# A change to a kernel

A Trainium2 kernel in raw Bass. Each change is traced through the code before it is run; then its result is given, and at the end why.

## The inputs

From the reference program:

~~~python
kernel_name = 'mk_macaron_d2_jaxref_r8_58c84e'
~~~

The reference program's inputs, by name, type and shape:

~~~text
L0_attn_x: float32 [32, 256, 128]
L0_attn_W_qkv: float32 [384, 128]
L0_attn_b_qkv: float32 [384]
L0_ffn_router_w: float32 [128, 8]
L0_ffn_w1: float32 [8, 128, 512]
L0_ffn_b1: float32 [8, 512]
L0_ffn_w2: float32 [8, 512, 128]
L0_ffn_b2: float32 [8, 128]
L0_ffn_gamma: float32 [8, 128]
L0_ffn_beta: float32 [8, 128]
L1_attn_w_q: float32 [128, 1024]
L1_attn_w_k: float32 [128, 1024]
L1_attn_w_v: float32 [128, 1024]
L1_attn_w_o: float32 [1024, 128]
L1_attn_rel_bias_table: float32 [32, 16]
L1_ffn_w_gate: float32 [352, 128]
L1_ffn_w_up: float32 [352, 128]
L1_ffn_w_down: float32 [128, 352]
~~~

## The kernel

This version passes the check below. Parts that the changes do not touch are left out, as marked.

~~~python
from contextlib import ExitStack
import numpy as np
import concourse.bass as bass
import concourse.mybir as mybir
F32 = mybir.dt.float32
F16 = mybir.dt.float16
I32 = mybir.dt.int32
U32 = mybir.dt.uint32
ALU = mybir.AluOpType
ACT = mybir.ActivationFunctionType
AX = mybir.AxisListType
P = 128
D = 128
SEQ = 256
BATCH = 32
TOKENS = BATCH * SEQ
TILES = TOKENS // P
GT = 4
GROUPS = TILES // GT
GN = GT * P
SEQ_TILES = SEQ // P
GROUP_SEQS = GN // SEQ
# ... lines 23 to 25 left out
class Memory:
    def __init__(self, nc, stack, prefix, clears=True):
        self.nc, self.stack, self.prefix = nc, stack, prefix
# ... lines 29 to 38 left out
    def sb(self, name, shape, dtype=F32):
        return self.stack.enter_context(self.nc.sbuf_tensor(self.prefix + name, shape, dtype))
    def ps(self, name, shape, dtype=F32):
        return self.stack.enter_context(self.nc.psum_tensor(self.prefix + name, shape, dtype))
    def sem(self, name):
        self.sems.append(self.stack.enter_context(self.nc.semaphore(self.prefix + name)))
        return self.sems[-1]
class Chain:
    def __init__(self, eng, sem):
        self.eng, self.sem, self.n = eng, sem, 0
# ... lines 49 to 51 left out
    def link(self, ins):
        self.n += 1
        ins.then_inc(self.sem, 1)
        self.eng.wait_ge(self.sem, self.n)
# ... lines 56 to 62 left out
def rsqrt(v, chain, y, var, t):
    rsqrt_guess(v, chain, y, var, t)
    for _ in range(NEWTON_STEPS):
        newton_step(v, chain, y, var, t)
class LayerNorm:
    def __init__(self, mem, rows, eps):
        self.rows, self.eps = rows, eps
        self.stats = mem.sb("ln_stats", [P, rows, 6])
        self.mv = mem.sb("ln_mean_var", [P, rows, 2])
        self.var = mem.sb("ln_var", [P, rows])
        self.tmp = mem.sb("ln_tmp", [P, rows])
        self.rstd = mem.sb("ln_rstd", [P, rows])
    PARTS = 2 + NEWTON_STEPS
    def statistics(self, v, chain, x, first_part=0):
# ... lines 77 to 95 left out
    def normalise(self, v, z, x):
        for r in range(self.rows):
            ins = v.tensor_scalar(z(r), x(r), self.mv[:, r, 0:1], self.rstd[:, r:r + 1], ALU.subtract, ALU.mult)
        return ins
def loop_groups(eng, first, last, body):
    if last > first:
        with eng.Fori(first, last) as i:
            body(i)
def there(i, n):
    return not isinstance(i, int) or 0 <= i + n < GROUPS
# ... lines 106 to 111 left out
def decay_attention(nc, name, x_res, ident, wqkv_dram, bqk_dram, bv_dram, decay_dram, combine):
    with ExitStack() as stack:
# ... lines 114 to 124 left out
        ln = LayerNorm(m, GT, 1e-5)
# ... lines 126 to 133 left out
        o_ps = m.ps("o_ps", [P, GT, D])
        loaded = m.sem("loaded")
        link = m.sem("link")
        stats_ready, z_ready = m.sem("stats_ready"), m.sem("z_ready")
        z_turned = m.sem("z_turned")
# ... lines 139 to 143 left out
        o_free = m.sem("o_free")
# ... lines 145 to 187 left out
        def _(act):
            def normalise(i):
                act.wait_ge(stats_ready, i + 1)
                if there(i, -1):
                    act.wait_ge(z_turned, i)
                for r in range(GT):
                    ins = act.activation(z[:, r:r + 1, :], x_res[:, bass.ds(i * GT + r, 1), :], ACT.Identity,
                                         bias=shift[:, r:r + 1], scale=ln.rstd[:, r:r + 1])
                ins.then_inc(z_ready, 1)
# ... lines 197 to 223 left out
        def _(pe):
            def turn(i):
                pe.wait_ge(z_ready, i + 1)
                if there(i, -1):
                    pe.wait_ge(zT_ready, i)
                for r in range(GT):
                    ins = pe.transpose(z_ps[:, r * P:(r + 1) * P], z[:, r, :], ident[:])
                ins.then_inc(z_turned, 1)
# ... lines 232 to 270 left out
EXPERTS = 8
D_FF = 512
CHUNKS = D_FF // P
TOP_K = 2
EXPERT_Z_SCALE = 2.0 ** 8
W1_SCALE = 2.0 ** 6
BLOCK_TILES = 2
BLOCK_ROWS = BLOCK_TILES * P
REGION = TOKENS + BLOCK_ROWS
ROW = D + 1
STEP = 8
STEPS = TILES // STEP
SET = 2
SET_TILES = SET * BLOCK_TILES
SETS = -(-(TOKENS * TOP_K // BLOCK_ROWS + EXPERTS - 1) // (2 * SET)) * 2
BLOCKS = SETS * SET
EMPTY_BLOCKS = BLOCKS - TOKENS * TOP_K // BLOCK_ROWS
EMPTY_START = EXPERTS * REGION
# ... lines 289 to 294 stand in the diff
def moe(nc, name, x_res, ident, a, dram_rows, dram_results, routes, top):
    with ExitStack() as stack:
        m = Memory(nc, stack, name)
        w = {key: m.sb(key, shape, dtype) for key, shape, dtype in (
            ("w1_high", [P, EXPERTS, CHUNKS, P], F16),
# ... lines 300 to 306 stand in the diff
        scattered, returned = ([top.sem(f"{name}{key}{b}") for b in range(2)] for key in ("scattered", "returned"))
        route_tokens(nc, name + "r_", x_res, ident, a, w, dram_rows, scattered)
        run_experts(nc, name + "e_", ident, w, dram_rows, dram_results, returned)
        return Combine(x_res, routes, dram_results)
def route_tokens(nc, name, x_res, ident, a, w, dram_rows, scattered):
    with ExitStack() as stack:
        m = Memory(nc, stack, name)
# ... lines 314 to 319 left out
        before = m.sb("before", [P, P], F16)
# ... lines 321 to 340 left out
        ln = LayerNorm(m, STEP, 1e-5)
# ... lines 342 to 351 left out
        t_ps = [m.ps(f"t_ps{b}", [P, GN]) for b in range(2)]
# ... lines 353 to 355 left out
        loaded, link = m.sem("loaded"), m.sem("link")
        stats_ready, z_ready, z_turned, zT_ready = m.sem("stats_ready"), m.sem("z_ready"), m.sem("z_turned"), m.sem("zT_ready")
# ... lines 358 to 360 left out
        carried = m.sem("carried")
        before_ready, z_doubled = m.sem("before_ready"), m.sem("z_doubled")
        weights_loaded = m.sem("weights_loaded")
        block = stack.enter_context(nc.Block())
        FIRST_LOADS = 16 * 6
        def step_pairs(eng, pair, behind_first=None):
# ... lines 367 to 369 left out
            loop_groups(eng, 1, STEPS // 2 - 1, pair)
            pair(STEPS // 2 - 1)
        def behind(j, s, n):
            return not isinstance(j, int) or 0 <= 2 * j + s + n < STEPS
        @block.sync
        def _(sp):
            sp.dma_start(router[:], a["router"]).then_inc(loaded, 16)
            sp.dma_start(expert_ids[:], a["expert_ids"].partition_broadcast(P)).then_inc(loaded, 16)
            sp.dma_start(region_start[:], a["region_start"].partition_broadcast(P)).then_inc(loaded, 16)
            sp.dma_start(before_f32[:], a["before"]).then_inc(loaded, 16)
            sp.dma_start(block_ids[:], a["block_ids"]).then_inc(loaded, 16)
            sp.dma_start(slots_f32[:], a["slots"]).then_inc(loaded, 16)
# ... lines 382 to 389 stand in the diff
                sp.dma_start(dram_rows[bass.ds(at, BLOCK_ROWS), :].rearrange("(t p) d -> p t d", p=P),
                             zeros[:, e * BLOCK_TILES:(e + 1) * BLOCK_TILES, :]).then_inc(padded, 16)
            sp.dma_start(dram_rows[EMPTY_START:EMPTY_START + EMPTY_BLOCKS * BLOCK_ROWS, :].rearrange("(t p) d -> p t d", p=P),
                         zeros[:, EXPERTS * BLOCK_TILES:SPARE_TILES, :]).then_inc(padded, 16)
            sp.wait_ge(padded, 16 * (EXPERTS + 1))
        @block.vector
        def _(v):
            chain = Chain(v, link)
            def statistics(i, first):
                ln.statistics_part(v, chain, lambda r: x_res[:, i * STEP + r, :], 0)
                if not first:
                    v.wait_ge(z_ready, i)
                ln.statistics(v, chain, None, first_part=1)
                v.scalar_tensor_tensor(shift[:], ln.mv[:, :, 0], -1.0, ln.rstd[:], ALU.mult, ALU.mult).then_inc(stats_ready, 1)
            def choose(j, s):
                i = j * 2 + s
                tiles = bass.ds(i * STEP, STEP)
# ... lines 407 to 413 left out
                v.tensor_tensor(spread[:, tiles], top[:, :, 1], top[:, :, 0], ALU.subtract).then_inc(spread_ready, 1)
# ... lines 415 to 420 left out
                v.tensor_tensor(both[:], hot[:, tiles, 0, :], hot[:, tiles, 1, :], ALU.add).then_inc(both_ready, 1)
# ... lines 422 to 432 left out
            def pair(j):
                chain.restart()
                for s in range(2):
                    if behind(j, s, 1):
                        statistics(j * 2 + s + 1, False)
                    choose(j, s)
# ... lines 439 to 480 left out
        def _(act):
            def normalise(j, s):
                i = j * 2 + s
                act.wait_ge(stats_ready, i + 1)
                if behind(j, s, -2):
                    act.wait_ge(scattered[s], j * SCATTERS)
                for r in range(STEP):
                    ins = act.activation(z[s][:, r:r + 1, 0, 0:D], x_res[:, bass.ds(i * STEP + r, 1), :], ACT.Identity,
                                         bias=shift[:, r:r + 1], scale=ln.rstd[:, r:r + 1])
                ins.then_inc(z_ready, 1)
            def second_copy(s):
                act.activation(z[s][:, :, 1, 0:D], z[s][:, :, 0, 0:D], ACT.Copy).then_inc(z_doubled, 1)
            def turned(i):
                for half in range(2):
                    act.wait_ge(z_turned, i * 2 + (half + 1))
                    act.activation(zT[:, half * GN:(half + 1) * GN], t_ps[half][:], ACT.Copy).then_inc(zT_ready, 1)
            def pair(j):
                for s in range(2):
                    normalise(j, s)
                    turned(j * 2 + s)
# ... lines 501 to 507 stand in the diff
                    act.activation(w["w1_high"][:, e, :, :], w1[:, e, :, :], ACT.Copy, scale=W1_SCALE).then_inc(w1_ready, 1)
            step_pairs(act, pair, keep_high_w1)
            act.wait_ge(spread_ready, STEPS)
            act.activation(tanh[:], spread[:], ACT.Tanh, scale=0.5).then_inc(tanh_ready, 1)
        @block.tensor
        def _(pe):
            def turn_and_route(j, s):
                i = j * 2 + s
                pe.wait_ge(z_ready, i + 1)
                for half in range(2):
                    for r in range(GT):
                        ins = pe.transpose(t_ps[half][:, r * P:(r + 1) * P], z[s][:, half * GT + r, 0, 0:D], ident[:])
                    ins.then_inc(z_turned, 1)
# ... lines 521 to 534 left out
            def pair(j):
                for s in range(2):
                    turn_and_route(j, s)
                    count_before(j * 2 + s)
# ... lines 539 to 542 left out
        def _(pool):
            def pair(j):
                for s in range(2):
                    pool.wait_ge(target_ready, j * 2 + (s + 1))
                    pool.sem_inc(carried, 1)
                    pool.wait_ge(z_doubled, j * 2 + (s + 1))
                    pool.sem_inc(carried, 1)
                    for r in range(STEP):
                        for k in range(TOP_K):
                            pool.indirect_dma_start(dram_rows, bass.IndirectOffsetOnAxis(ap=target[s][:, r, k:k + 1], axis=0),
                                                    z[s][:, r, k, :], None).then_inc(scattered[s], 16)
            step_pairs(pool, pair)
            pool.wait_ge(scattered[0], STEPS // 2 * SCATTERS)
            pool.wait_ge(scattered[1], STEPS // 2 * SCATTERS)
# ... lines 557 to 566 stand in the diff
        res = [m.sb(f"res{b}", [P, SET_TILES, D]) for b in range(2)]
        scaled = [m.sb(f"scaled{b}", [P, SET_TILES, D]) for b in range(2)]
        result = [m.sb(f"result{b}", [P, SET_TILES, D]) for b in range(2)]
        ln = LayerNorm(m, 2 * SET_TILES, 1e-6)
        t_ps = [m.ps(f"t_ps{b}", [P, BLOCK_ROWS]) for b in range(SET)]
# ... lines 572 to 578 stand in the diff
        carried = m.sem("carried")
        block = stack.enter_context(nc.Block())
# ... lines 581 to 610 stand in the diff
                    sp.dma_start(affine[q][:, b, :, :], w["affine"][:, bass.ds(e, 1), :, :].rearrange("p e a d -> p (e a) d"))\
                        .then_inc(affine_loaded[q], 16)
# ... lines 613 to 645 stand in the diff
                for half in range(HALVES):
                    if not (early(n, 1) and b == 0):
                        pe.wait_ge(h_ready, (n * SET + b) * HALVES + (half + 1 - HALVES))
                    for c in range(half * 2, half * 2 + 2):
                        high = w["w1_high"][:, bass.ds(e, 1), c, :].rearrange("p e f -> p (e f)")
                        low = w["w1_low"][:, bass.ds(e, 1), c, :].rearrange("p e f -> p (e f)")
                        pe.matmul(h_ps[half][:, c % 2, :], high, zT_high[:, b, :], start=True, stop=False)
                        pe.matmul(h_ps[half][:, c % 2, :], high, zT_low[:, b, :], start=False, stop=False)
                        ins = pe.matmul(h_ps[half][:, c % 2, :], low, zT_high[:, b, :], start=False, stop=True)
                    ins.then_inc(h_done, 1)
            def down(n, s, b, e):
                pe.wait_ge(h_ready, (n * SET + b) * HALVES + HALVES)
                if b == 0 and not early(n, 2):
                    pe.wait_ge(o_free, n - 1)
                for t in range(BLOCK_TILES):
                    for c in range(CHUNKS):
                        ins = pe.matmul(o_ps[s][:, b * BLOCK_TILES + t, :], hT[:, b, c, t * P:(t + 1) * P],
                                        w["w2"][:, bass.ds(e, 1), c, :].rearrange("p e d -> p (e d)"),
# ... lines 664 to 689 stand in the diff
                act.wait_ge(z_turned, n * SET + (b + 1))
                if not early(n, 1):
                    act.wait_ge(h_done, (n * SET + (b + 1 - SET)) * HALVES)
                act.activation(zT_high[:, b, :], t_ps[b][:], ACT.Copy, scale=EXPERT_Z_SCALE).then_inc(high_ready, 1)
            def hidden(n, b):
                e = expert(act, n, b)
                for half in range(HALVES):
                    act.wait_ge(h_done, (n * SET + b) * HALVES + (half + 1))
                    for c in range(half * 2, half * 2 + 2):
# ... lines 699 to 711 stand in the diff
                keep_high(0, b)
# ... lines 713 to 719 stand in the diff
            def keep_low(n, b):
# ... lines 721 to 731 stand in the diff
                chain.link(ins)
# ... lines 733 to 751 stand in the diff
                                                 affine[q][:, r // BLOCK_TILES, BETA, :], ALU.mult, ALU.add)
                ins.then_inc(result_ready, 1)
            def ring(j):
                chain.restart()
# ... lines 756 to 796 stand in the diff
                pool.wait_ge(slot_ready, n + 1)
                pool.sem_inc(carried, 1)
                for t in range(SET_TILES):
# ... lines 800 to 815 stand in the diff
    def __init__(self, x_res, routes, dram_results):
        self.x_res, self.gate = x_res, routes["gate"]
        self.results = dram_results[0:TOP_K * TOKENS, :].rearrange("(k t p) d -> p t k d", p=P, k=TOP_K)
    def allocate(self, m, groups):
# ... lines 820 to 823 left out
        self.carried = m.sem("carried")
    def load(self, sp, i, first):
        for r in range(GT):
            if not (isinstance(i, int) and i == 0):
                sp.wait_ge(self.landed[r], i * (16 * TOP_K))
                sp.sem_inc(self.carried, 1)
            if r == 0 and first > 0:
                sp.wait_ge(self.added, i - (first - 1))
                sp.sem_inc(self.carried, 1)
            at = bass.ds((i - first) * GT + r, 1)
            for k in range(TOP_K):
                sp.dma_start(self.got[:, at, k, :], self.results[:, bass.ds(i * GT + r, 1), k, :]).then_inc(self.landed[r], 16)
# ... lines 836 to 839 left out
    def add(self, v, i, first=0):
# ... lines 841 to 850 left out
        v.sem_inc(self.carried, 1)
FP4_BLOCK = 16
INNER = 352
INNER_CHUNKS = [(c, min(P, INNER - c)) for c in range(0, INNER, P)]
CHUNK_COUNT = len(INNER_CHUNKS)
# ... lines 856 to 862 left out
PAIR = 2
class Fp4:
# ... lines 865 to 882 left out
    def scales(self, v, chain, src):
        chain.link(self.peaks(v, src))
        return self.scales_of_peaks(v, chain)
# ... lines 886 to 900 left out
class Fp4Stream:
# ... lines 902 to 917 left out
    def scales(self, v, floor):
        return v.scalar_tensor_tensor(self.scale[:], self.peak, 1.0 / FP4_MAX, floor[:].to_broadcast([P, self.blocks]),
                                      ALU.mult, ALU.max)
    def invert(self, v):
        return v.reciprocal(self.inverse[:], self.raised[:])
    def divide(self, eng, src, part=0, parts=1):
        at, size, blocks = self.width // parts * part, self.width // parts, self.blocks // parts
# ... lines 925 to 927 left out
    def size(self, act, sized, part=0, parts=1):
        at, size = self.width // parts * part, self.width // parts
        return act.activation(sized, self.ratio[:, at:at + size], ACT.Abs, scale=STEP_SCALE)
    def round_up(self, v, sized, part=0, parts=1):
        at, size = self.width // parts * part, self.width // parts
        return v.scalar_tensor_tensor(self.steps[:, at:at + size], sized, ROUND, self.ratio[:, at:at + size], ALU.max, ALU.add)
    def round_back(self, v, sized, part=0, parts=1):
        at, size = self.width // parts * part, self.width // parts
# ... lines 936 to 939 left out
class Fp4Weights:
    HALVES = 2 * CHUNK_COUNT * P
    LOADS = 16 * (2 * CHUNK_COUNT + 1)
    def __init__(self, m, w_up_gate, w_down, ident, a):
        self.w_up_gate, self.w_down, self.ident, self.a = w_up_gate, w_down, ident, a
        self.rows = m.sb("rows", [P, self.HALVES + INNER])
        self.quant = Fp4(m, "w", self.HALVES + INNER)
        self.t_ps = [m.ps(f"w_ps{n}", [P, CHUNK_COUNT * P]) for n in range(3)]
# ... lines 948 to 964 left out
    def turn(self, pe):
        pe.wait_ge(self.quantised, 1)
        for n in range(2):
            for c in range(CHUNK_COUNT):
                col = (n * CHUNK_COUNT + c) * P
                ins = pe.transpose(self.t_ps[n][:, c * P:(c + 1) * P], self.rows[:, col:col + P], self.ident[:])
            ins.then_inc(self.turned, 1)
        for c, (at, size) in enumerate(INNER_CHUNKS):
            ins = pe.transpose(self.t_ps[2][0:size, c * P:(c + 1) * P], self.rows[:, self.HALVES + at:self.HALVES + at + size],
                               self.ident[:])
        ins.then_inc(self.turned, 1)
# ... lines 976 to 979 left out
        for c, (_, size) in enumerate(INNER_CHUNKS):
            act.activation(self.w_down[0:size, c, :], self.t_ps[2][0:size, c * P:(c + 1) * P], ACT.Copy).then_inc(self.kept, 1)
        act.wait_ge(self.kept, 2 + CHUNK_COUNT)
def fp4_ffn(nc, name, x_res, ident, w_up_gate, w_down, ln, raw_there, out_dram):
    with ExitStack() as stack:
# ... lines 985 to 994 left out
        floor = m.sb("floor", [P, 1])
        gate_ps = m.ps("gate_ps", [P, PAIR, 512])
        up_ps = m.ps("up_ps", [P, PAIR, 512])
        t_ps = m.ps("t_ps", [P, GN])
        o_ps = m.ps("o_ps", [P, GT, D])
        size_ps = m.ps("size_ps", [P, PAIR, 512])
        HALVES = GT // PAIR
        HALF_W = PAIR * INNER
        h_sizes = [size_ps[:, r % PAIR, 0:INNER] for r in range(GT)]
        quant_h = Fp4Stream(m, "h", GT * INNER, size_ps[:, 0, INNER:INNER + GT * INNER // FP4_BLOCK])
        quant_z = Fp4Stream(m, "z", GT * D, size_ps[:, 1, INNER:INNER + GT * D // FP4_BLOCK])
        link, pad_ready, stats_ready = m.sem("link"), m.sem("pad_ready"), m.sem("stats_ready")
        z_ready, z_inverted, z_divided, z_sized = m.sem("z_ready"), m.sem("z_inverted"), m.sem("z_divided"), m.sem("z_sized")
        z_rounded, zq_ready, z_turned, zqT_ready = m.sem("z_rounded"), m.sem("zq_ready"), m.sem("z_turned"), m.sem("zqT_ready")
        gate_done, up_done, silu_ready, h_ready = m.sem("gate_done"), m.sem("up_done"), m.sem("silu_ready"), m.sem("h_ready")
        h_inverted, h_divided, h_sized = m.sem("h_inverted"), m.sem("h_divided"), m.sem("h_sized")
        h_rounded, hq_ready = m.sem("h_rounded"), m.sem("hq_ready")
        h_turned, hqT_ready, o_done, o_free = m.sem("h_turned"), m.sem("hqT_ready"), m.sem("o_done"), m.sem("o_free")
        stored, carried = m.sem("stored"), m.sem("carried")
# ... lines 1014 to 1017 left out
        def _(sp):
            def store(i):
                sp.wait_ge(o_free, i + 2)
                sp.sem_inc(carried, 1)
                sp.dma_start(out_dram[:, bass.ds(i * GT, GT), :], x_res[:, bass.ds(i * GT, GT), :]).then_inc(stored, 16)
            if out_dram is not None:
                loop_groups(sp, 0, GROUPS, store)
                sp.wait_ge(stored, 16 * GROUPS)
        @block.vector
        def _(v):
# ... lines 1028 to 1040 left out
            def hidden(i, half):
                v.wait_ge(up_done, i * HALVES + (half + 1))
                v.wait_ge(silu_ready, i * HALVES + (half + 1))
                if there(i, -1):
                    v.wait_ge(h_divided, (i - 1) * HALVES + (half + 1))
                at = half * HALF_W
                v.tensor_tensor(h[:, at:at + HALF_W].rearrange("p (r n) -> p r n", n=INNER), silu[:],
                                up_ps[:, :, 0:INNER], ALU.mult).then_inc(h_ready, 1)
            def h_scales(i):
                v.wait_ge(h_ready, (i + 1) * HALVES)
# ... lines 1051 to 1062 stand in the diff
                    quant_h.round_back(v, h_sizes[r], r, GT).then_inc(h_rounded, 1)
            def add_output(i):
                v.wait_ge(o_done, i + 1)
                xg = x_res[:, bass.ds(i * GT, GT), :]
                v.scalar_tensor_tensor(xg, o_ps[:], 0.5, xg, ALU.mult, ALU.add).then_inc(o_free, 1)
            def body(i):
# ... lines 1069 to 1077 stand in the diff
                    add_output(i - 2)
                if there(i, 2):
                    z_scales(i + 2)
            v.sem_inc(o_free, 1)
            chain.restart()
            chain.link(v.memset(floor[:], FP4_FLOOR))
            if not raw_there:
                ln.raw(v, 0, TILES, x_res)
            chain.link(v.memset(ln.tmp[:], 0.0))
            ln.statistics(v, chain, None, first_part=1)
            v.scalar_tensor_tensor(shift[:], ln.mv[:, :, 0], -1.0, ln.rstd[:], ALU.mult, ALU.mult).then_inc(stats_ready, 1)
            z_scales(0)
            z_round(0)
# ... lines 1091 to 1097 stand in the diff
        def _(pool):
            def z_divide(i):
                pool.wait_ge(z_inverted, i + 1)
# ... lines 1101 to 1103 left out
            def z_rescale(i):
                pool.wait_ge(z_rounded, i + 1)
                if there(i, -1):
                    pool.wait_ge(z_turned, i)
                quant_z.rescale(pool, zq[:]).then_inc(zq_ready, 1)
            def h_divide(i):
                pool.wait_ge(h_inverted, i + 1)
                for half in range(HALVES):
                    quant_h.divide(pool, h[:], half, HALVES).then_inc(h_divided, 1)
            def h_rescale(i):
# ... lines 1114 to 1116 left out
                quant_h.rescale(pool, hq[:, 0:GT * INNER]).then_inc(hq_ready, 1)
# ... lines 1118 to 1132 left out
        def _(act):
            def normalise(i):
                if there(i, -1):
                    act.wait_ge(z_divided, i)
                for r in range(GT):
                    t = bass.ds(i * GT + r, 1)
                    ins = act.activation(z[:, r * D:(r + 1) * D], x_res[:, t, :].rearrange("p t d -> p (t d)"), ACT.Identity,
                                         bias=shift[:, t], scale=ln.rstd[:, t])
                ins.then_inc(z_ready, 1)
            def z_size(i):
# ... lines 1143 to 1145 left out
                quant_z.size(act, z_sizes[:]).then_inc(z_sized, 1)
            def h_size(i, r):
                if r % PAIR == 0:
                    act.wait_ge(h_divided, i * HALVES + (r // PAIR + 1))
                if r == 1 and there(i, 2):
                    act.wait_ge(z_inverted, i + 3)
                if r >= PAIR:
                    act.wait_ge(h_rounded, i * GT + (r - PAIR + 1))
                quant_h.size(act, h_sizes[r], r, GT).then_inc(h_sized, 1)
            def z_turn(i):
                act.wait_ge(z_turned, i + 1)
                if there(i, -1):
                    act.wait_ge(up_done, i * HALVES)
                act.activation(zqT[:], t_ps[:], ACT.Copy).then_inc(zqT_ready, 1)
            def gates(i, half):
                act.wait_ge(gate_done, i * HALVES + (half + 1))
                if there(i, -1) or half > 0:
                    act.wait_ge(h_ready, i * HALVES + half)
                act.activation(silu[:], gate_ps[:, :, 0:INNER], ACT.Silu).then_inc(silu_ready, 1)
            def h_turn(i, r):
                act.wait_ge(h_turned, i * GT + (r + 1))
                act.activation(hqT[r % 2][:], t_ps[:, 0:CHUNK_COUNT * P].rearrange("p (c t) -> p c t", t=P),
                               ACT.Copy).then_inc(hqT_ready, 1)
            def finish(i):
                if not isinstance(i, int) or i >= 2:
                    h_turn(i - 2, 0)
                h_size(i - 1, 1)
            def body(i):
                if there(i, -1):
                    finish(i)
                gates(i, 1)
                if there(i, -2):
# ... lines 1178 to 1186 stand in the diff
                    normalise(i + 2)
                if there(i, -2):
                    h_turn(i - 2, 3)
# ... lines 1190 to 1192 left out
                h_size(i, 0)
            act.preload_act_table_set("silu_and_others")
            act.wait_ge(stats_ready, 1)
            normalise(0)
# ... lines 1197 to 1201 left out
            last = GROUPS - 1
# ... lines 1203 to 1211 left out
        def _(pe):
            def z_turn(i):
# ... lines 1214 to 1220 left out
                ins.then_inc(z_turned, 1)
# ... lines 1222 to 1248 left out
            def down(i, r):
                pe.wait_ge(hqT_ready, i * GT + (r + 1))
                if r == 0:
                    pe.wait_ge(o_free, i + 1)
                for c, (_, size) in enumerate(INNER_CHUNKS):
                    ins = pe.matmul(o_ps[:, r, :], hqT[r % 2][0:size, c, :], w_down[0:size, c, :],
                                    start=(c == 0), stop=(c == CHUNK_COUNT - 1))
                if r == GT - 1:
                    ins.then_inc(o_done, 1)
            def body(i):
                ahead, behind = there(i, 1), there(i, -1)
# ... lines 1260 to 1284 left out
            last = GROUPS - 1
# ... lines 1286 to 1295 left out
QUAD = 4
QUADS = HEADS // QUAD
# ... lines 1298 to 1345 left out
        link = m.sem("link")
# ... lines 1347 to 1379 left out
def bias_attention(nc, name, x_res, ident, bias, norms, a):
    with ExitStack() as stack:
# ... lines 1382 to 1404 left out
        t_ps = [m.ps(f"t_ps{b}", [P, SEQ_TILES, SEQ]) for b in range(2)]
        o_ps = [m.ps(f"o_ps{b}", [P, 2, SEQ]) for b in range(GROUP_SEQS)]
        act_ps = m.ps("act_ps", [P, 512])
        v_ps = m.ps("v_ps", [P, QUAD * D])
        loaded, link = m.sem("loaded"), m.sem("link")
# ... lines 1410 to 1444 left out
        def a_heads(n):
            first = n // 2 * 2 * QUAD + n % 2
# ... lines 1447 to 1459 left out
        def early(i, k, n):
            return isinstance(i, int) and i * GROUP_UNITS + k < n
# ... lines 1462 to 1569 left out
        def _(act):
            def normalise(i):
                for r in range(GT):
                    t = bass.ds(i * GT + r, 1)
                    ins = act.activation(z[:, r:r + 1, :], x_res[:, t, :], ACT.Identity, bias=shift[:, t], scale=norms.rstd[:, t])
                ins.then_inc(z_ready, 1)
# ... lines 1576 to 1601 left out
            def body(i, first, ahead):
                for k in range(GROUP_UNITS):
# ... lines 1604 to 1613 left out
                    slot = v_slot_behind(i, k, first, ahead)
# ... lines 1615 to 1647 left out
            last = GROUPS - 1
# ... lines 1649 to 1651 left out
        def _(pool):
            def normalise(i, k):
                pool.wait_ge(inverse_ready, i * GROUP_UNITS + (k + 1))
                pool.tensor_tensor(prob[k % PROBS][:], prob[k % PROBS][:],
                                   inverse[k % PROBS][:].unsqueeze(2).to_broadcast([P, SEQ_TILES, SEQ]), ALU.mult)\
                    .then_inc(prob_ready, 1)
# ... lines 1658 to 1666 left out
        def _(pe):
# ... lines 1668 to 1715 left out
            def outputs(i, k):
                g, b, hd = quad_of(k), k % UNITS // QUAD, k % QUAD
                first, last = g == 0 and hd == 0, g == QUADS - 1 and hd == QUAD - 1
# ... lines 1719 to 1779 left out
            last = GROUPS - 1
# ... lines 1781 to 1785 left out
def build(nc, a, out):
# ... lines 1787 to 1789 left out
    with ExitStack() as stack:
        m = Memory(nc, stack, "top_", clears=False)
        x_res = m.sb("x_res", [P, TILES, D])
        ident = m.sb("ident", [P, P])
# ... lines 1794 to 1805 left out
        dram_rows, dram_results = sparse_buffers(nc)
# ... lines 1807 to 1823 left out
def shape_constants():
# ... lines 1825 to 1830 left out
    half, exact = BUCKETS // 2, BUCKETS // 4
# ... lines 1832 to 1838 left out
    return {"bucket_of": bucket_of, "ident": np.eye(P, dtype=np.float32), "decay": decay.astype(np.float32),
            "expert_ids": np.arange(EXPERTS, dtype=np.float32),
            "region_start": np.arange(EXPERTS, dtype=np.float32) * REGION,
            "block_ids": np.arange(BLOCKS, dtype=np.float32)[None, :],
            "slots": np.concatenate([token_slots.reshape(P, TILES * TOP_K), spare_slots], axis=1).astype(np.float32),
            "before": np.triu(np.ones((P, P), np.float32), 1)}
def layouts(w):
    def c(a):
        return np.ascontiguousarray(a)
    return {
        "x": c(w["L0_attn_x"].reshape(TOKENS, D)),
        "wqkv": c(w["L0_attn_W_qkv"].T),
        "bqk": c(w["L0_attn_b_qkv"].reshape(3, D)[0:2].T),
        "router": c(w["L0_ffn_router_w"]),
# ... lines 1853 to 1859 stand in the diff
        "bias_table": c(w["L1_attn_rel_bias_table"]),
        "wqT": c(w["L1_attn_w_q"].T.reshape(HEADS // 2, P, D).transpose(1, 0, 2)),
        "wkT": c(w["L1_attn_w_k"].T.reshape(HEADS // 2, P, D).transpose(1, 0, 2)),
# ... lines 1863 to 1878 left out
~~~

## The check

Each version is built for the chip and then run in the instruction-level simulator with its race detector on. The run must end, and the outputs must be finite and agree with the reference within bounds. A version can fail by a data race, a semaphore race, a deadlock, NaN or inf, wrong values, a read of memory that it has not written, or a refusal by the build. The simulator fills memory that was never written with NaN and refuses most reads of bytes that still belong to an earlier tile.

## Change 1, to the kernel above

~~~diff
--- before.py
+++ after.py
@@ -289,6 +289,7 @@
 SPARE_TILES = (EXPERTS + EMPTY_BLOCKS) * BLOCK_TILES
 SCATTERS = 16 * STEP * TOP_K
 RING = 4
+SLOTS = 6
 def sparse_buffers(nc):
     return (nc.dram_tensor("rows_by_expert", (EMPTY_START + EMPTY_BLOCKS * BLOCK_ROWS, ROW), F32, kind="Internal").ap(),
             nc.dram_tensor("results_by_token", (TOP_K * TOKENS + SPARE_TILES * P, D), F32, kind="Internal").ap())
@@ -300,7 +301,8 @@
             ("w1_low", [P, EXPERTS, CHUNKS, P], F16),
             ("w2", [P, EXPERTS, CHUNKS, D], F32),
             ("b1", [P, EXPERTS, CHUNKS], F32),
-            ("affine", [P, EXPERTS, 3, D], F32),
+            ("affine", [P, EXPERTS, 2, D], F32),
+            ("b2", [P, EXPERTS, D], F32),
             ("expert_of", [1, BLOCKS], I32),
             ("row_of", [1, BLOCKS], I32))}
         w.update(routes)
@@ -382,8 +384,9 @@
             sp.dma_start(w1[:], a["w1"]).then_inc(weights_loaded, 16)
             sp.dma_start(w["w2"][:], a["w2"]).then_inc(weights_loaded, 16)
             sp.dma_start(w["b1"][:], a["b1"]).then_inc(weights_loaded, 16)
-            sp.dma_start(w["affine"][:], a["affine"].partition_broadcast(P)).then_inc(weights_loaded, 16)
-            sp.wait_ge(weights_loaded, 16 * 4)
+            for key in ("affine", "b2"):
+                sp.dma_start(w[key][:], a[key].partition_broadcast(P)).then_inc(weights_loaded, 16)
+            sp.wait_ge(weights_loaded, 16 * 5)
             sp.wait_ge(tail_ready, 1)
             for e in range(EXPERTS):
                 at = sp.value_load(tail[0:1, e:e + 1], min_val=0, max_val=EXPERTS * REGION - BLOCK_ROWS)
@@ -501,7 +504,7 @@
                     second_copy(s)
             act.preload_act_table_set("gelu_and_others")
             def keep_high_w1():
-                act.wait_ge(weights_loaded, 16 * 4)
+                act.wait_ge(weights_loaded, 16 * 5)
                 for e in range(EXPERTS):
                     if e > 0:
                         act.wait_ge(w1_ready, 2 * e)
@@ -557,10 +560,11 @@
 def run_experts(nc, name, ident, w, dram_rows, dram_results, returned):
     with ExitStack() as stack:
         m = Memory(nc, stack, name)
-        z = [m.sb(f"z{b}", [P, SET_TILES, ROW]) for b in range(RING)]
-        slot = [m.sb(f"slot{b}", [P, SET_TILES], U32) for b in range(RING)]
-        z_b2 = [m.sb(f"z_b2{b}", [P, SET_TILES, D]) for b in range(RING)]
-        affine = [m.sb(f"affine{b}", [P, SET, 3, D]) for b in range(RING)]
+        z = [m.sb(f"z{b}", [P, SET_TILES, ROW]) for b in range(2)]
+        b2 = [m.sb(f"b2{b}", [P, SET, D]) for b in range(2)]
+        slot = [m.sb(f"slot{b}", [P, SET_TILES], U32) for b in range(SLOTS)]
+        z_b2 = [m.sb(f"z_b2{b}", [P, SET_TILES, D]) for b in range(2)]
+        affine = [m.sb(f"affine{b}", [P, SET, 2, D]) for b in range(RING)]
         zT_high = m.sb("zT_high", [P, SET, BLOCK_ROWS], F16)
         zT_low = m.sb("zT_low", [P, SET, BLOCK_ROWS], F16)
         hT = m.sb("hT", [P, SET, CHUNKS, BLOCK_ROWS])
@@ -572,7 +576,8 @@
         h_ps = [m.ps(f"h_ps{b}", [P, 2, BLOCK_ROWS]) for b in range(CHUNKS // 2)]
         o_ps = [m.ps(f"o_ps{b}", [P, SET_TILES, D]) for b in range(2)]
         link, z_turned, high_ready, low_ready = m.sem("link"), m.sem("z_turned"), m.sem("high_ready"), m.sem("low_ready")
-        z_loaded = [m.sem(f"z_loaded{b}") for b in range(RING)]
+        z_loaded = [m.sem(f"z_loaded{b}") for b in range(2)]
+        b2_loaded = [m.sem(f"b2_loaded{b}") for b in range(2)]
         affine_loaded = [m.sem(f"affine_loaded{b}") for b in range(RING)]
         h_done, h_ready, o_done, o_free = m.sem("h_done"), m.sem("h_ready"), m.sem("o_done"), m.sem("o_free")
         slot_ready, zb_ready, result_ready = m.sem("slot_ready"), m.sem("zb_ready"), m.sem("result_ready")
@@ -581,30 +586,33 @@
         HALVES = CHUNKS // 2
         SET_LOADS = 16 * SET
         SET_RETURNS = 16 * SET_TILES
-        GAMMA, BETA, B2 = range(3)
-        def set_rings(eng, ring, unrolled=1):
-            for j in range(unrolled):
-                ring(j)
-            loop_groups(eng, unrolled, SETS // RING - 1, ring)
-            ring(SETS // RING - 1)
-        def behind(j, q, n):
-            return not isinstance(j, int) or 0 <= RING * j + q + n < SETS
+        GAMMA, BETA = range(2)
+        def set_rings(eng, size, ring):
+            ring(0)
+            loop_groups(eng, 1, SETS // size - 1, ring)
+            ring(SETS // size - 1)
+        def behind(j, q, n, size=RING):
+            return not isinstance(j, int) or 0 <= size * j + q + n < SETS
         def early(n, first):
             return isinstance(n, int) and n < first
         def expert(eng, n, b):
             return eng.value_load(w["expert_of"][0:1, bass.ds(n * SET + b, 1)], min_val=0, max_val=EXPERTS - 1)
-        def nth_in_ring(j, q, n):
-            return j + (q + n) // RING, (q + n) % RING
+        def nth_of_two(j, q, n, size):
+            return j * (size // 2) + (q + n) // 2, (q + n) % 2
         def tiles(b):
             return slice(b * BLOCK_TILES, (b + 1) * BLOCK_TILES)
         @block.sync
         def _(sp):
-            def load_rows(n, q):
+            def load_rows(n, s):
                 for b in range(SET):
                     at = sp.value_load(w["row_of"][0:1, bass.ds(n * SET + b, 1)], min_val=0,
                                        max_val=EMPTY_START + EMPTY_BLOCKS * BLOCK_ROWS - BLOCK_ROWS)
-                    sp.dma_start(z[q][:, tiles(b), :], dram_rows[bass.ds(at, BLOCK_ROWS), :].rearrange("(t p) d -> p t d", p=P))\
-                        .then_inc(z_loaded[q], 16)
+                    sp.dma_start(z[s][:, tiles(b), :], dram_rows[bass.ds(at, BLOCK_ROWS), :].rearrange("(t p) d -> p t d", p=P))\
+                        .then_inc(z_loaded[s], 16)
+            def load_b2(n, s):
+                for b in range(SET):
+                    e = expert(sp, n, b)
+                    sp.dma_start(b2[s][:, b, :], w["b2"][:, bass.ds(e, 1), :].rearrange("p e d -> p (e d)")).then_inc(b2_loaded[s], 16)
             def load_affine(n, q):
                 for b in range(SET):
                     e = expert(sp, n, b)
@@ -613,33 +621,33 @@
             def ring(j):
                 for q in range(RING):
                     n = j * RING + q
-                    if behind(j, q, 3):
-                        if not early(n, 1):
-                            sp.wait_ge(z_turned, n * SET)
+                    if behind(j, q, 2):
+                        sp.wait_ge(z_turned, n * SET + SET)
+                        sp.sem_inc(carried, 1)
+                        sp.wait_ge(zb_ready, n + 1)
+                        sp.sem_inc(carried, 1)
+                        load_rows(n + 2, q % 2)
+                        load_b2(n + 2, q % 2)
+                    if behind(j, q, 1):
+                        if not early(n, 3):
+                            sp.wait_ge(result_ready, n - 2)
                             sp.sem_inc(carried, 1)
-                            sp.wait_ge(zb_ready, n)
-                            sp.sem_inc(carried, 1)
-                        load_rows(n + 3, (q + 3) % RING)
-                    if behind(j, q, 2):
-                        if not early(n, 2):
-                            sp.wait_ge(result_ready, n - 1)
-                            sp.sem_inc(carried, 1)
-                        load_affine(n + 2, (q + 2) % RING)
-            load_rows(0, 0)
-            load_rows(1, 1)
+                        load_affine(n + 1, (q + 1) % RING)
+            for n in range(2):
+                load_rows(n, n)
+            for n in range(2):
+                load_b2(n, n)
             load_affine(0, 0)
-            load_rows(2, 2)
-            load_affine(1, 1)
-            set_rings(sp, ring)
+            set_rings(sp, RING, ring)
         @block.tensor
         def _(pe):
-            def turn(n, b, nth, q):
+            def turn(n, b, nth, s):
                 if b == 0:
-                    pe.wait_ge(z_loaded[q], nth * SET_LOADS + SET_LOADS)
+                    pe.wait_ge(z_loaded[s], nth * SET_LOADS + SET_LOADS)
                 if not early(n, 1):
                     pe.wait_ge(low_ready, n * SET + (b + 1 - SET))
                 for t in range(BLOCK_TILES):
-                    ins = pe.transpose(t_ps[b][:, t * P:(t + 1) * P], z[q][:, b * BLOCK_TILES + t, 0:D], ident[:])
+                    ins = pe.transpose(t_ps[b][:, t * P:(t + 1) * P], z[s][:, b * BLOCK_TILES + t, 0:D], ident[:])
                 ins.then_inc(z_turned, 1)
             def up(n, b, e):
                 pe.wait_ge(low_ready, n * SET + (b + 1))
@@ -664,26 +672,26 @@
                                         start=(c == 0), stop=(c == CHUNKS - 1))
                 if b == SET - 1:
                     ins.then_inc(o_done, 1)
-            def ring(j):
-                now = [expert(pe, j * RING, b) for b in range(SET)]
-                for q in range(RING):
-                    n = j * RING + q
+            def pair(j):
+                now = [expert(pe, j * 2, b) for b in range(SET)]
+                for q in range(2):
+                    n = j * 2 + q
                     following = []
                     for b in range(SET):
-                        if behind(j, q, 1):
+                        if q == 0:
                             following.append(expert(pe, n + 1, b))
-                        down(n, q % 2, b, now[b])
-                        if behind(j, q, 1):
-                            up(n + 1, b, following[b])
-                        if behind(j, q, 2):
-                            turn(n + 2, b, *nth_in_ring(j, q, 2))
+                        down(n, q, b, now[b])
+                        if behind(j, q, 1, 2):
+                            up(n + 1, b, following[b] if q == 0 else expert(pe, n + 1, b))
+                        if behind(j, q, 2, 2):
+                            turn(n + 2, b, *nth_of_two(j, q, 2, 2))
                     now = following
             for b in range(SET):
                 turn(0, b, 0, 0)
             for b in range(SET):
                 up(0, b, expert(pe, 0, b))
                 turn(1, b, 0, 1)
-            set_rings(pe, ring)
+            set_rings(pe, 2, pair)
         @block.scalar
         def _(act):
             def keep_high(n, b):
@@ -699,13 +707,13 @@
                         ins = act.activation(hT[:, b, c, :], h_ps[half][:, c % 2, :], ACT.Gelu, scale=1.0 / (EXPERT_Z_SCALE * W1_SCALE),
                                              bias=w["b1"][:, bass.ds(e, 1), c])
                     ins.then_inc(h_ready, 1)
-            def ring(j):
-                for q in range(RING):
-                    n = j * RING + q
+            def pair(j):
+                for q in range(2):
+                    n = j * 2 + q
                     for b in range(SET):
-                        if behind(j, q, 1):
+                        if behind(j, q, 1, 2):
                             hidden(n + 1, b)
-                        if behind(j, q, 2):
+                        if behind(j, q, 2, 2):
                             keep_high(n + 2, b)
             act.preload_act_table_set("gelu_and_others")
             for b in range(SET):
@@ -713,7 +721,7 @@
             for b in range(SET):
                 hidden(0, b)
                 keep_high(1, b)
-            set_rings(act, ring)
+            set_rings(act, 2, pair)
         @block.vector
         def _(v):
             chain = Chain(v, link)
@@ -721,11 +729,10 @@
                 v.wait_ge(high_ready, n * SET + (b + 1))
                 v.scalar_tensor_tensor(zT_low[:, b, :], t_ps[b][:], EXPERT_Z_SCALE, zT_high[:, b, :], ALU.mult, ALU.subtract)\
                     .then_inc(low_ready, 1)
-            def residual(n, q):
-                s = q % 2
+            def residual(n, s):
                 v.wait_ge(o_done, n + 1)
                 v.wait_ge(zb_ready, n + 1)
-                v.tensor_tensor(res[s][:], o_ps[s][:], z_b2[q][:], ALU.add).then_inc(o_free, 1)
+                v.tensor_tensor(res[s][:], o_ps[s][:], z_b2[s][:], ALU.add).then_inc(o_free, 1)
                 v.wait_ge(o_free, n + 1)
                 for r in range(SET_TILES):
                     ins = v.bn_stats(ln.stats[:, s * SET_TILES + r, :], res[s][:, r, :])
@@ -733,19 +740,20 @@
                 for r in range(SET_TILES):
                     ins = v.bn_aggr(ln.mv[:, s * SET_TILES + r, :], ln.stats[:, s * SET_TILES + r, :])
                 chain.link(ins)
-            def roots_of_pair():
-                chain.link(v.tensor_scalar(ln.var[:], ln.mv[:, :, 1], ln.eps, None, ALU.add))
-                rsqrt(v, chain, ln.rstd[:], ln.var[:], ln.tmp[:])
-            def normalise(n, nth, q):
-                s = q % 2
-                v.wait_ge(affine_loaded[q], nth * SET_LOADS + SET_LOADS)
+            def roots(first, last):
+                at = slice(first * SET_TILES, last * SET_TILES)
+                chain.link(v.tensor_scalar(ln.var[:, at], ln.mv[:, at, 1], ln.eps, None, ALU.add))
+                rsqrt(v, chain, ln.rstd[:, at], ln.var[:, at], ln.tmp[:, at])
+            def normalise(n, j, q):
+                s, nth = q % 2, j * (RING // 2) + q // 2
+                v.wait_ge(affine_loaded[q], j * SET_LOADS + SET_LOADS)
                 for r in range(SET_TILES):
                     at = s * SET_TILES + r
                     ins = v.scalar_tensor_tensor(scaled[s][:, r, :], res[s][:, r, :], ln.mv[:, at, 0:1],
                                                  affine[q][:, r // BLOCK_TILES, GAMMA, :], ALU.subtract, ALU.mult)
                 chain.link(ins)
                 if not early(n, 2):
-                    v.wait_ge(returned[s], (nth * (RING // 2) + q // 2) * SET_RETURNS)
+                    v.wait_ge(returned[s], nth * SET_RETURNS)
                 for r in range(SET_TILES):
                     at = s * SET_TILES + r
                     ins = v.scalar_tensor_tensor(result[s][:, r, :], scaled[s][:, r, :], ln.rstd[:, at:at + 1],
@@ -756,41 +764,43 @@
                 for q in range(RING):
                     n = j * RING + q
                     if behind(j, q, -1):
-                        residual(n - 1, (q - 1) % RING)
+                        residual(n - 1, (q - 1) % 2)
                     if behind(j, q, 2):
                         keep_low(n + 2, 0)
                     if behind(j, q, -2):
                         if q % 2 == 0:
-                            roots_of_pair()
-                        normalise(n - 2, *nth_in_ring(j, q, -2))
+                            roots(0, 2)
+                        normalise(n - 2, j + (q - 2) // RING, (q - 2) % RING)
                     if behind(j, q, 2):
                         keep_low(n + 2, 1)
             for n in range(2):
                 for b in range(SET):
                     keep_low(n, b)
-            set_rings(v, ring)
-            residual(SETS - 1, RING - 1)
-            roots_of_pair()
-            normalise(SETS - 2, SETS // RING - 1, RING - 2)
-            normalise(SETS - 1, SETS // RING - 1, RING - 1)
+            set_rings(v, RING, ring)
+            last = SETS // RING - 1
+            roots(0, 1)
+            normalise(SETS - 2, last, RING - 2)
+            residual(SETS - 1, 1)
+            roots(1, 2)
+            normalise(SETS - 1, last, RING - 1)
         @block.gpsimd
         def _(pool):
-            def take(n, nth, q):
-                pool.wait_ge(z_loaded[q], nth * SET_LOADS + SET_LOADS)
+            def take(n, nth, s, q):
+                pool.wait_ge(z_loaded[s], nth * SET_LOADS + SET_LOADS)
                 pool.sem_inc(carried, 1)
-                if not early(n, RING):
-                    pool.wait_ge(returned[q % 2], (nth * (RING // 2) + q // 2 - 1) * SET_RETURNS)
+                if not early(n, SLOTS):
+                    pool.wait_ge(returned[s], (nth - (SLOTS // 2 - 1)) * SET_RETURNS)
                     pool.sem_inc(carried, 1)
-                pool.tensor_copy(slot[q][:], z[q][:, :, D:ROW].bitcast(U32).rearrange("p t o -> p (t o)")).then_inc(slot_ready, 1)
-                pool.wait_ge(affine_loaded[q], nth * SET_LOADS + SET_LOADS)
+                pool.tensor_copy(slot[q][:], z[s][:, :, D:ROW].bitcast(U32).rearrange("p t o -> p (t o)")).then_inc(slot_ready, 1)
+                pool.wait_ge(b2_loaded[s], nth * SET_LOADS + SET_LOADS)
                 pool.sem_inc(carried, 1)
-                if not early(n, RING):
-                    pool.wait_ge(o_free, n - (RING - 1))
+                if not early(n, 2):
+                    pool.wait_ge(o_free, n - 1)
                     pool.sem_inc(carried, 1)
                 shape = [P, SET, BLOCK_TILES, D]
-                pool.tensor_tensor(z_b2[q][:].rearrange("p (b t) d -> p b t d", b=SET),
-                                   z[q][:, :, 0:D].rearrange("p (b t) d -> p b t d", b=SET),
-                                   affine[q][:, :, B2, :].unsqueeze(2).to_broadcast(shape), ALU.add).then_inc(zb_ready, 1)
+                pool.tensor_tensor(z_b2[s][:].rearrange("p (b t) d -> p b t d", b=SET),
+                                   z[s][:, :, 0:D].rearrange("p (b t) d -> p b t d", b=SET),
+                                   b2[s][:].unsqueeze(2).to_broadcast(shape), ALU.add).then_inc(zb_ready, 1)
             def give_back(n, q):
                 pool.wait_ge(result_ready, n + 1)
                 pool.sem_inc(carried, 1)
@@ -800,16 +810,16 @@
                     pool.indirect_dma_start(dram_results, bass.IndirectOffsetOnAxis(ap=slot[q][:, t:t + 1], axis=0),
                                             result[q % 2][:, t, :], None).then_inc(returned[q % 2], 16)
             def ring(j):
-                for q in range(RING):
-                    n = j * RING + q
-                    if behind(j, q, -2):
-                        give_back(n - 2, (q - 2) % RING)
-                    if behind(j, q, 1):
-                        take(n + 1, *nth_in_ring(j, q, 1))
-            take(0, 0, 0)
-            set_rings(pool, ring)
-            give_back(SETS - 2, RING - 2)
-            give_back(SETS - 1, RING - 1)
+                for q in range(SLOTS):
+                    n = j * SLOTS + q
+                    if behind(j, q, 1, SLOTS):
+                        take(n + 1, *nth_of_two(j, q, 1, SLOTS), (q + 1) % SLOTS)
+                    if behind(j, q, -2, SLOTS):
+                        give_back(n - 2, (q - 2) % SLOTS)
+            take(0, 0, 0, 0)
+            set_rings(pool, SLOTS, ring)
+            give_back(SETS - 2, SLOTS - 2)
+            give_back(SETS - 1, SLOTS - 1)
             for s in range(2):
                 pool.wait_ge(returned[s], SETS // 2 * SET_RETURNS)
 class Combine:
@@ -1051,12 +1061,13 @@
                 chain.link(quant_h.peaks(v, h[:]))
                 chain.link(quant_h.raised_scales(v, floor))
                 quant_h.invert(v).then_inc(h_inverted, 1)
-            def h_round(i):
-                v.wait_ge(h_sized, i * GT + 1)
-                if there(i, -1):
-                    v.wait_ge(hq_ready, i)
-                quant_h.scales(v, floor)
-                for r in range(GT):
+            def h_round(i, half):
+                if half == 0:
+                    v.wait_ge(h_sized, i * GT + 1)
+                    if there(i, -1):
+                        v.wait_ge(hq_ready, i)
+                    quant_h.scales(v, floor)
+                for r in range(half * PAIR, half * PAIR + PAIR):
                     if r > 0:
                         v.wait_ge(h_sized, i * GT + (r + 1))
                     chain.link(quant_h.round_up(v, h_sizes[r], r, GT))
@@ -1069,9 +1080,11 @@
                 chain.restart()
                 hidden(i, 0)
                 if there(i, -1):
-                    h_round(i - 1)
+                    h_round(i - 1, 0)
                 if there(i, 1):
                     z_round(i + 1)
+                if there(i, -1):
+                    h_round(i - 1, 1)
                 hidden(i, 1)
                 h_scales(i)
                 if there(i, -2):
@@ -1091,7 +1104,8 @@
             z_scales(1)
             groups_in_order(v, body)
             chain.restart()
-            h_round(GROUPS - 1)
+            for half in range(HALVES):
+                h_round(GROUPS - 1, half)
             add_output(GROUPS - 2)
             add_output(GROUPS - 1)
         @block.gpsimd
@@ -1178,9 +1192,10 @@
                     h_turn(i - 2, 1)
                 if there(i, -1):
                     h_size(i - 1, 2)
-                    h_size(i - 1, 3)
                 if there(i, 1):
                     z_size(i + 1)
+                if there(i, -1):
+                    h_size(i - 1, 3)
                 if there(i, -2):
                     h_turn(i - 2, 2)
                 if there(i, 2):
@@ -1853,7 +1868,8 @@
         "w1": c(w["L0_ffn_w1"].reshape(EXPERTS, D, CHUNKS, P).transpose(1, 0, 2, 3)),
         "b1": c(w["L0_ffn_b1"].reshape(EXPERTS, CHUNKS, P).transpose(2, 0, 1)),
         "w2": c(w["L0_ffn_w2"].reshape(EXPERTS, CHUNKS, P, D).transpose(2, 0, 1, 3)),
-        "affine": c(np.stack([w["L0_ffn_gamma"], w["L0_ffn_beta"], w["L0_ffn_b2"]], axis=1)),
+        "affine": c(np.stack([w["L0_ffn_gamma"], w["L0_ffn_beta"]], axis=1)),
+        "b2": c(w["L0_ffn_b2"]),
         "w_gate": c(w["L1_ffn_w_gate"]),
         "w_up": c(w["L1_ffn_w_up"]),
         "w_down": c(w["L1_ffn_w_down"]),
~~~

### Trace

1. The hunks in order.
- Constants: `SLOTS = 6`.
- `moe`: `affine` [P,8,2,D] and a new `b2` [P,8,D].
- `route_tokens`: five weight loads, and both printed waits on `weights_loaded` rise to 16*5.
- `run_experts` buffers: `z`, `z_b2` and the new `b2` have two slots, `slot` has six, `affine` four without B2. `z_loaded` and `b2_loaded` have two semaphores each.
- Helpers: `set_rings(eng, size, ring)`, `behind` with a size, `nth_of_two`.
- SP: `load_rows`, `load_b2` and `load_affine` get new waits.
- PE and ACT run pairs; the Vector engine gets `roots(first, last)` and a new tail; Pool runs rings of six with `take` before `give_back`.
- `fp4_ffn`: `h_round` is split in halves around `z_round`; ACT moves `z_size(i + 1)` before `h_size(i - 1, 3)`.
- Host layouts: `b2` leaves `affine`.

2. Constants: 64 blocks plus 7 is 71, so SETS = 36 and BLOCKS = 72. Rings of 4, 6 and 2 divide 36 into 9, 6 and 18 trips. SBUF falls: `z` by 4128 B, `z_b2` by 4096, ring `affine` by 4096, against 2048 for `b2` and 32 for `slot`. The semaphore count is unchanged.

3. Are weights complete before use? The loads are w1, w2, b1, affine and b2, 5 × 16 = 80, matching both printed waits. `a["b2"]` is [8,128], broadcast to [P,8,128]; `affine` stacks to [8,2,128]. Shapes agree.

4. SP trip n loads set n+2 into slot n%2. Is the old set finished? `z_turned >= 2n+2` says PE turned set n, and `zb_ready >= n+1` says Pool finished `take(n)`, covering z, its slot column and b2. Both consumers have passed their waits on `z_loaded[s]`, so the next increments cannot meet an old wait. `nth_of_two` gives j+1 for a pair at offset 2, and for six slots 3j+(q+1)//2; at j=1, q=5 set 12 gives nth 6, s 0, correct.

5. `load_affine(n + 1)` at n=3 refills slot 0 for set 4 after `result_ready >= 1`, so set 0 is normalised. At n=34 it loads set 35 after 32 results, so set 31 is done. Correct.

6. Pool: `take(6)` reuses slot 0 and waits `returned[0] >= (3-2)*64`, that is set 0 returned. Could set 2's increments meet that? `give_back(2)` follows `result_ready >= 3`, and `normalise(2)` itself waited `returned[0] >= 64`. The count was complete before set 2 issued, so no. `z_b2` for set n is rewritten after `o_free >= n-1`, when `residual(n-2)` has read it.

7. Can the tighter rings deadlock? PE's `turn(n+1, 0)` needs SP trip n-1, which needs `take(n-1)`, which needs `residual(n-3)`, which needs `down(n-3)`. Pool's earlier `give_back(n-5)` needs `normalise(n-5)`, in Vector trip n-3. Every dependency goes to a smaller set, so no cycle appears.

8. Vector tail: the ring ends with `residual(34)` and `normalise(33)`. `roots(0, 1)` covers columns 0:4 for set 34, then `residual(35)` and `roots(1, 2)` cover 4:8. PE's pair reads `following` at q=0 and loads the expert afresh at q=1; trip 17 skips set 36. No fault.

9. FP4 banks. `size_ps` is [P, 2, 512] fp32, two 2 KiB banks. `h_sizes[r]` is bank r%2, columns 0:352. `quant_h.peak` is bank 0, columns 352:440; `quant_z.peak` is bank 1, columns 352:384. ACT's `h_size` writes these banks, and the Vector `scales` reads `self.peak`.

10. Does splitting `h_round` hang? `z_round(i+1)` needs `z_size(i+1)`, after `h_size(i-1, 2)`, which needs `h_rounded >= (i-1)*4+1`. Half 0 supplies that. Pool's body order is left out, so its side is unverified.

11. What orders `h_size(i-1, 3)` against `z_round(i+1)`? The former waits only `h_rounded >= (i-1)*4+2`, given by half 0, and `h_divided`. In the earlier order, all of `h_round(i-1)` finished before `z_round(i+1)`; its last round waited for `h_sized` of r=3, so ACT's bank 1 writes were over. Now half 1, which holds that wait, comes after `z_round`. ACT issues `z_size` and then `h_size(i-1, 3)` at once, while `z_sized` releases `z_round`.

12. Does `z_round` touch bank 1? Its body is left out. Printed lines show `scales` as a Fp4Stream method separate from `raised_scales`, with `quant_h.scales` called in `h_round` after `hq_ready` protects the old scale. The z stream has the same class and the same split names. On the printed lines nothing keeps `scales` in `z_scales(i+2)` from rewriting the scale before the Pool `z_rescale(i+1)` ran, so the read of `quant_z.peak` likely belongs in `z_round`. This is an inference, though a strong one. The guard `if r == 1 and there(i, 2): act.wait_ge(z_inverted, i + 3)` covers the peaks' writing and inversion; r=3 has it only through ACT's earlier r=1.

13. With i=1: Vector rounds r=0 and r=1 of group 0, then `z_round(2)` reads bank 1 columns 352:384. ACT, past `z_size(2)`, writes bank 1 columns 0:352 for group 0's r=3. The Trainium skill states on its PSUM page that two engines on one bank and quadrant collide even at disjoint columns. All four quadrants are shared, and no semaphore stands between.

14. Forecast: the expert pipeline's waits hold, and the new tail is sound. The risk met is the lost order between ACT's r=3 size write and the Vector read of the z peaks in the same PSUM bank, recurring in every group that has both i-1 and i+1. A bank conflict is expected, resting on the inferred `scales` call in `z_round`; the unseen Pool order is a lesser risk.

Verdict before the run: it fails with a data race (chance of passing: 27 in 100).

### Result

The version passed the check.

## Why change 1 passed

A near version failed with a data race:

~~~text
RaceCondition: Single-core race (core 0)
WRITE(p0_e_z0) without proper synchronization with prior op READ(p0_e_z0) which is Pool instruction #135, but this WRITE is only synchronized with Pool instructions through #133. The current op is SDMA packets on HWDGE queue of SP (qSPDynamicHW) engines 0,1,2,3,4,5,6,7,8,9,10,11,12,13,14,15 (#32 on engine 0).
Prior Instruction I-5712 :  PL TensorTensor out=[dt.float32@p0_e_z_b20_set:[[512, 128], [1, 512]]] in=[dt.float32@p0_e_z0_set:[[516, 128], [129, 4], [1, 128]], dt.float32@p0_e_b20_set:[[256, 128], [128, 2], [0, 2], [1, 128]]] op=AluOpType.add  update:S[p0_e_zb_ready]++1
[cut]
~~~

From that version to this one:

~~~diff
--- before.py
+++ after.py
@@ -625,9 +625,7 @@
                         sp.wait_ge(z_turned, n * SET + SET)
                         sp.sem_inc(carried, 1)
-                        sp.wait_ge(slot_ready, n + 1)
+                        sp.wait_ge(zb_ready, n + 1)
                         sp.sem_inc(carried, 1)
                         load_rows(n + 2, q % 2)
-                        sp.wait_ge(zb_ready, n + 1)
-                        sp.sem_inc(carried, 1)
                         load_b2(n + 2, q % 2)
                     if behind(j, q, 1):
~~~

The tightest place is SP refilling a two-slot buffer. `load_rows(n + 2, q % 2)` overwrites `z[s]`, which set n has three readers of: the PE transposes, Pool's copy into `slot[q]`, and Pool's `tensor_tensor` adding `z[s][:, :, 0:D]` and `b2[s]` into `z_b2[s]`. `z_turned >= n * SET + SET` covers the transposes. `sp.wait_ge(zb_ready, n + 1)` covers the last Pool reader, and the copy precedes it on Pool.

The near version issued `load_rows` with only `sp.wait_ge(slot_ready, n + 1)` for Pool, which reports the copy, and waited on `zb_ready` only before `load_b2`. Its message names the pair: an SP DMA write of `p0_e_z0` against Pool TensorTensor #135 (I-5712) reading `p0_e_z0`, with Pool known only through #133, likely the slot copy. Moving the `zb_ready` wait ahead of `load_rows` closes that. The rule is read from code and message: here the waits before `load_rows` must cover the last reader on each engine.

In the kernel before the change, `z` had four slots. `load_rows(n + 3, ...)` waited `zb_ready >= n`, which covers set n-1, the previous holder of that slot.

The trace in hindsight. The verdict was wrong. It rested on steps 12 and 13, which put the `quant_z.peak` read in `z_round`, calling it "an inference, though a strong one", by analogy with `h_round` and on the ground that `z_scales(i+2)` would overwrite a scale Pool still needed. No wait inside `z_scales` was considered.

The printed guard `if r == 1 and there(i, 2): act.wait_ge(z_inverted, i + 3)` does not settle where that read is: it makes ACT wait for the z inversion before its r=1 write, but the printed `h_round` calls `quant_h.scales`, which reads the h peaks, after the h inversion. The run reported no bank conflict. `z_round`'s body is not printed, and nothing shown says whether the race detector reports two engines on disjoint columns of one bank, so the pass does not show the inference of step 12 to be false and settles nothing about the chip.

Step 7 also skipped a link. `keep_low(n-1, 0)` comes before `normalise(n-5)` in Vector trip n-3, so the chain passes through `turn(n-1)`. It still descends, so no cycle results. Step 11 gives `h_size(i-1, 3)` a wait on `h_divided`, but the code makes that wait only where `r % PAIR == 0`; r=3 has it only through ACT's earlier r=2.

Step 4 was right and is what the near run confirms.

To carry over. When a ring of buffers is cut to fewer slots, list every reader of the slot and check that the waits before the refill cover the last of them on each engine, not an earlier one on the same engine. Do not forecast a bank conflict on a read whose place was only inferred.
